# A change to a kernel

A Trainium2 kernel in raw Bass. Each change is traced through the code before it is run; then its result is given, and at the end why.

## The inputs

From the reference program:

~~~python
kernel_name = 'mk_seq_postln_d2_jaxref_r8_f2ff04'
~~~

The reference program's inputs, by name, type and shape:

~~~text
L0_attn_x: float32 [2, 1024, 128]
L0_attn_Wq: float32 [128, 128]
L0_attn_bq: float32 [128]
L0_attn_Wk: float32 [128, 128]
L0_attn_bk: float32 [128]
L0_attn_Wv: float32 [128, 1024]
L0_attn_bv: float32 [1024]
L0_attn_gamma: float32 [128]
L0_attn_beta: float32 [128]
L0_ffn_w1_w: float32 [512, 128]
L0_ffn_w1_s: float32 [512]
L0_ffn_w2_w: float32 [512, 128]
L0_ffn_w2_s: float32 [512]
L0_ffn_h1_w: float32 [512, 512]
L0_ffn_h1_s: float32 [512]
L0_ffn_h2_w: float32 [512, 512]
L0_ffn_h2_s: float32 [512]
L0_ffn_w3_w: float32 [128, 512]
L0_ffn_w3_s: float32 [128]
L1_attn_Wq: float32 [128, 128]
L1_attn_Wk: float32 [128, 128]
L1_attn_Wv: float32 [128, 128]
L1_attn_conv_q: float32 [128, 4]
L1_attn_conv_k: float32 [128, 4]
L1_attn_conv_v: float32 [128, 4]
L1_attn_Wb: float32 [128, 4]
L1_attn_fir_short: float32 [4, 32, 3]
L1_attn_fir_long: float32 [4, 32, 31]
L1_attn_Wg: float32 [128, 4]
L1_attn_bg: float32 [4]
L1_attn_Wl: float32 [128, 12]
L1_attn_bl: float32 [12]
L1_attn_log_temp: float32 [4]
L1_attn_rms_w: float32 [32]
L1_attn_Wo: float32 [128, 128]
L1_ffn_k0: bool [256, 512]
L1_ffn_k1: bool [512, 512]
L1_ffn_k2: bool [512, 128]
L1_ffn_s0: float32 []
L1_ffn_s1: float32 []
L1_ffn_s2: float32 []
~~~

## The kernel

This version passes the check below. Parts that the changes do not touch are left out, as marked.

~~~python
import concourse.bass as bass
from concourse import mybir
from contextlib import ExitStack
F32, F32R, BF16, U8 = mybir.dt.float32, mybir.dt.float32r, mybir.dt.bfloat16, mybir.dt.uint8
ALU = mybir.AluOpType
ACT = mybir.ActivationFunctionType
AX = mybir.AxisListType
P = 128
D = 128
B, S = 2, 1024
NT = B * S // P
GT = 512
GROUPS = B * S // GT
# ... lines 14 to 16 left out
SCORE_SCALE = float(DK0) ** -0.5
FH = 512
FB = FH // P
LN_EPS = 1e-5
C = 32
CONV, FIRS, FIRL = 4, 3, 31
# ... lines 23 to 41 left out
def program(nc, dr, out_dram, x_dram, q_scratch, k_scratch, ctx):
    def sb(name, shape, dt=F32):
        return ctx.enter_context(nc.sbuf_tensor(name, shape, dt))
    def sem(name):
        return ctx.enter_context(nc.semaphore(name))
    ps = ctx.enter_context(nc.psum_tensor("ps", [P, 8, 512], F32))
    X = sb("X", [P, NT, D])
    ident, ident_bf = sb("ident", [P, P]), sb("ident_bf", [P, P], BF16)
    neg_half = sb("neg_half", [P, 16])
    st6, mv, rs = sb("st6", [P, GROUPS, 4, 6]), sb("mv", [P, GROUPS, 4, 2]), sb("rs", [P, GROUPS, 4])
    xn = sb("xn", [P, 2, 4, P])
    eps_l2, eps_rms = sb("eps_l2", [P, 1]), sb("eps_rms", [P, 1])
    wqkv, wgates = sb("wqkv", [P, 3, P]), sb("wgates", [P, 20])
    prep = sb("prep", [P, 4 * P * CONV])
# ... lines 56 to 62 stand in the diff
    w4_in, wc_full_ready, wc_ready = sem("w4_in"), sem("wc_full_ready"), sem("wc_ready")
    W4_LOADS = 12
    CONVS = "kqv"
    ffn_weights = ExitStack()
# ... lines 67 to 77 left out
    def sb(name, shape, dt=F32):
        return sub.enter_context(nc.sbuf_tensor(name, shape, dt))
# ... lines 80 to 85 left out
    MAXB, RINGB, PVB = 0, 4, 7
# ... lines 87 to 116 left out
    def sb4(name, shape, dt=F32):
        return sub.enter_context(nc.sbuf_tensor(name, shape, dt))
    def sb_kept(name, shape, dt=F32):
        return ctx.enter_context(nc.sbuf_tensor(name, shape, dt))
# ... lines 121 to 127 stand in the diff
    vtok = sb4("vtok", [P, NT, P])
    sq = sb4("sq", [P, 2, GT])
    gates, mixw = sb4("gates", [P, NT, 8]), sb4("mixw", [P, NT, 12])
    gmax, gsum = sb4("gmax", [P, NT, 4]), sb4("gsum", [P, NT, 4])
    keep_local = sb4("keep_local", [P, NT, 4])
    wo1 = sb4("wo1", [P, P])
    oss, ors = sb4("oss", [P, GROUPS, 16]), sb4("ors", [P, GROUPS, 16])
    fir_s, fir_l = sb4("fir_s", [P, FIRS]), sb4("fir_l", [P, FIRL])
    rmsw, zero = sb4("rmsw", [P, 1]), sb4("zero", [P, 1])
    LIVE = NT * P + 2 * GT + NT * 32 + P + GROUPS * 32 + TAPS + 2
# ... lines 138 to 153 stand in the diff
    filtered_tok = filtered[:].rearrange("p k h (n g e) -> p k g n h e", n=4, g=4)
# ... lines 155 to 160 stand in the diff
        o = (4 * n + h) * 64
        return inv_flat[r, b].rearrange("p i e -> p (i e)")[:, o:o + 64]
    def rows(ap, g):
        return ap[:, GT * g:GT * g + GT]
    def v_rows(g):
        return vpad[:, g // 2, FIRL - 1 + GT * (g % 2):FIRL - 1 + GT * (g % 2) + GT]
    def heads(ap):
        return ap.rearrange("p (n h e) -> p n h e", h=4, e=C)
    def per_head(ap):
        return ap.rearrange("p n (h o) -> p n h o", o=1).broadcast_to([P, ap.shape[1], 4, C])
    FINAL = (0, 2, 1, 3)
    sub.close()
# ... lines 173 to 183 stand in the diff
    last_stage = ExitStack()
    def sb5(name, shape, dt=F32):
        return last_stage.enter_context(nc.sbuf_tensor(name, shape, dt))
    sb5("live", [P, LIVE])
# ... lines 188 to 198 stand in the diff
        def sem_first(name):
            first_sems.append(sem(name))
            return first_sems[-1]
        x_in = [sem_first(f"x_in{g}") for g in range(GROUPS)]
# ... lines 203 to 209 left out
        q_hi, k_hi, q_lo, k_lo, v_ready = sem_first("q_hi"), sem_first("k_hi"), sem_first("q_lo"), sem_first("k_lo"), sem_first("v_ready")
# ... lines 211 to 215 left out
        ring_psum, ring_done = sem_first("ring_psum"), sem_first("ring_done")
        pv_done, folded_ready, out_divided, out_added = sem_first("pv_done"), sem_first("folded_ready"), sem_first("out_divided"), sem_first("out_added")
# ... lines 218 to 252 left out
        def sem4(name, n=1):
            made = [next(again, None) or sem(f"{name}{i}") for i in range(n)]
            return made if n > 1 else made[0]
        rest_in, signs_in = sem4("rest_in"), sem4("signs_in")
        diag_ready, wo_scaled = sem4("diag_ready"), sem4("wo_scaled")
        xT_psum, xf_ready, xhi_ready, xlo_ready = sem4("x2T_psum"), sem4("xf_ready"), sem4("xhi_ready"), sem4("xlo_ready")
        conv_psum, silu_done = sem4("conv_psum"), sem4("silu_done4")
        gates_psum, gates_biased, gates_exp, beta_ready, mix_done = (sem4("gates_psum"), sem4("gates_biased"), sem4("gates_exp"),
                                                                     sem4("beta_ready"), sem4("mix_done"))
        sq_ready, ss_psum, ln_done, rn_ready, normed = (sem4("sq_ready"), sem4("ss_psum"), sem4("ln_done"), sem4("rn_ready"),
                                                        sem4("qk_normed"))
        vtok_psum, vtok_ready, ktok_psum, ktok_ready, vb_ready, kb_ready = (
            sem4("vtok_psum"), sem4("vtok_ready"), sem4("ktok_psum"), sem4("ktok_ready"), sem4("vb_ready", 2), sem4("kb_ready", 2))
        tri_psum, att_psum, tri_masked, att_ready, low_ready = (sem4("tri_psum"), sem4("att_psum"), sem4("tri_masked"),
                                                                sem4("att_ready"), sem4("low_ready", 2))
        low_stored, low_in, inv_ready, inv_stored, inv_in = (sem4("low_stored", 2), sem4("low_in", 2), sem4("inv_ready", 2),
                                                             sem4("inv_stored", 2), sem4("inv_in", 2))
# ... lines 270 to 275 stand in the diff
        local_ready = sem4("local_ready")
        blended, osq_ready, oss_ready, ors_ready, o_scaled = (sem4("blended"), sem4("osq_ready"), sem4("oss_ready"), sem4("ors_ready"),
                                                              sem4("o_scaled"))
# ... lines 279 to 289 stand in the diff
            for g in range(GROUPS):
                sp.dma_start(X[:, 4 * g:4 * g + 4, :], xg[:, 4 * g:4 * g + 4, :]).then_inc(x_in[g], 16)
            def store_q(g, rows, done):
                b, cols = g // 2, slice(GT * (g % 2), GT * (g % 2) + GT)
                sp.wait_ge(q_lo, g + 1)
                sp.dma_start(q_scratch[b, rows, 0:2, cols], qsp[g][rows].bitcast(F32)).then_inc(done, 16)
                sp.dma_start(q_scratch[b, rows, 2:3, cols], qsp[g][rows, 0:1].bitcast(F32)).then_inc(done, 16)
            def store_k(g, rows, done):
                b, cols = g // 2, slice(GT * (g % 2), GT * (g % 2) + GT)
                sp.wait_ge(k_lo, g + 1)
                sp.dma_start(k_scratch[b, rows, 1:3, cols], ksp[g][rows].bitcast(F32)).then_inc(done, 16)
                sp.dma_start(k_scratch[b, rows, 0:1, cols], ksp[g][rows, 0:1].bitcast(F32)).then_inc(done, 16)
# ... lines 302 to 324 left out
            for r in (48, 112):
                sp.dma_start(kst[r:r + 2, :, :].bitcast(F32), ones_row.rearrange("p (o t) -> p o t", o=1).broadcast_to([2, STACKS, S])).then_inc(ones_in, 16)
# ... lines 327 to 333 left out
            def load_ffn_weights(i):
                if i < 3:
                    o, name = ((W1, "w1"), (W2, "w2"))[i - 1]
                    sp.dma_start(w_raw[:, o:o + FH], dr[f"L0_ffn_{name}_w"]).then_inc(w_in, 16)
                elif i < 11:
                    o, name = ((WH1, "h1"), (WH2, "h2"))[(i - 3) // FB]
                    k = (i - 3) % FB
                    sp.dma_start(w_raw[:, o + FH * k:o + FH * k + FH], dr[f"L0_ffn_{name}_w"][P * k:P * k + P, :]).then_inc(w_in, 16)
# ... lines 342 to 344 left out
            for h in range(NH):
# ... lines 346 to 360 left out
                if h == 7:
                    for i, n in enumerate(CONVS):
                        sp.dma_start(wqkv[:, i, :], dr[f"L1_attn_W{n}"]).then_inc(w4_in, 16)
                        sp.dma_start(tap_rows[:, i, :], dr[f"L1_attn_conv_{n}"].rearrange("(o c) k -> o (c k)", o=1).broadcast_to([P, P * CONV])).then_inc(w4_in, 16)
# ... lines 365 to 368 left out
                if h == 8:
# ... lines 370 to 372 left out
                    for dst, name, n in ((gate_bias[:, 0:4], "bg", 4), (gate_bias[:, 4:16], "bl", 12), (temp[:], "log_temp", 4)):
                        sp.dma_start(dst, dr["L1_attn_" + name].rearrange("(o n) -> o n", o=1).broadcast_to([P, n])).then_inc(w4_in, 16)
# ... lines 375 to 384 left out
            sp.dma_start(k0[:], dr["L1_ffn_k0"].rearrange("(a p) n -> p a n", p=P)).then_inc(signs_in, 16)
            sp.dma_start(k1[:], dr["L1_ffn_k1"].rearrange("(a p) n -> p a n", p=P)).then_inc(signs_in, 16)
            sp.dma_start(k2[:], dr["L1_ffn_k2"].rearrange("(a p) n -> p a n", p=P)).then_inc(signs_in, 16)
            for i in range(3):
                sp.dma_start(s_in[:, i:i + 1], dr[f"L1_ffn_s{i}"].rearrange("(o n) -> o n", o=1).broadcast_to([P, 1])).then_inc(signs_in, 16)
            for b in range(B):
                sp.wait_ge(low_ready[b], 2)
                for h in range(4):
                    sp.dma_start(low_dram[b, h].rearrange("n c t e -> (c t) n e"), low[:, h, 8 * b:8 * b + 8, :]).then_inc(low_stored[b], 16)
# ... lines 394 to 417 stand in the diff
                n, m = j + 1, C - 1 - j
                part = prod[:, b, 0:n, 0:m]
                link(engine.tensor_tensor(part, lp[:, b, j + 1:C, j:j + 1].rearrange("p i o -> p o i").broadcast_to([P, n, m]),
                                          tp[:, b, 0:n, j:j + 1].broadcast_to([P, n, m]), ALU.mult))
                ins = engine.tensor_tensor(tp[:, b, 0:n, j + 1:C], tp[:, b, 0:n, j + 1:C], part, ALU.subtract)
                if j < C - 2:
                    link(ins)
                else:
                    ins.then_inc(inv_ready[b], 1)
# ... lines 427 to 429 left out
        def times_beta(engine, eng, g):
            for i, ready, done in ((0, vtok_ready, vb_ready), (1, ktok_ready, kb_ready)):
                eng.wait_ge(ready, g + 1)
# ... lines 433 to 438 left out
        def triangles_times_beta(engine, eng, g):
            eng.wait_ge(tri_masked, g + 1)
# ... lines 441 to 446 left out
        def _(act):
            def split_x1(g):
                act.wait_ge(x1T_psum, g + 1)
                nc.scalar.copy(x1t_hi[:], ps[:, 1, :]).then_inc(x1T_hi, 1)
            def silus(g):
                for o in range(FB):
# ... lines 453 to 455 left out
                    nc.scalar.activation(hf[:, o, :], ps[:, o, :], ACT.Silu, scale=ffn_scale[:, 0, o:o + 1]).then_inc(gate_silu, 1)
            def gated_hi(g):
                for o in range(FB):
                    act.wait_ge(h_ready, 4 * g + o + 1)
                    nc.scalar.copy(h2_hi[:, 0, o, :], hf[:, o, :]).then_inc(hi2_ready, 1)
            def gelu(g, layer, o):
                act.wait_ge(hid2_psum, 8 * g + 4 * (layer - 1) + o + 1)
                act.wait_ge(lo2_ready, 12 * g + 4 * (layer - 1) + o + 1)
                bank, scale = ps[:, 4 * (layer - 1) + o, :], ffn_scale[:, 1 + layer, o:o + 1]
                nc.scalar.activation(hf[:, o, :], bank, ACT.Gelu, scale=scale)
                nc.scalar.activation(h2_hi[:, layer, o, :], bank, ACT.Gelu, scale=scale).then_inc(hi2_ready, 1)
            def scale_y2(g):
# ... lines 468 to 470 left out
                nc.scalar.activation(y2_feat[:], ps[:, 7, :], ACT.Copy, scale=w3s[:, 0:1]).then_inc(y2_scaled, 1)
            def load_x(g):
# ... lines 473 to 475 left out
                nc.scalar.copy(xf[:], ps[:, 0, :]).then_inc(xf_ready, 1)
                cols = slice(CONV - 1 + GT * (g % 2), CONV - 1 + GT * (g % 2) + GT)
                nc.scalar.copy(x_hi[:, g // 2, cols], ps[:, 0, :]).then_inc(xhi_ready, 1)
            def norms(g, i):
# ... lines 480 to 482 left out
                nc.scalar.activation(rn[:, i, :], ps[:, (3, 2)[i], :], ACT.Ln, bias=eps_l2[:, 0:1]).then_inc(ln_done, 1)
                act.wait_ge(ln_done, 2 * g + i + 1)
                nc.scalar.activation(rn[:, i, :], rn[:, i, :], ACT.Exp, scale=-0.5).then_inc(rn_ready, 1)
            def vtok_copy(g):
                act.wait_ge(vtok_psum, g + 1)
                nc.scalar.copy(vtok[:, 4 * g:4 * g + 4, :].rearrange("p n d -> p (n d)"), ps[:, 0, :]).then_inc(vtok_ready, 1)
# ... lines 489 to 509 left out
            def leading_k(g):
                act.wait_ge(k_psum, g + 1)
                nc.scalar.activation(ksp[g][:, 0, :], ps[:, K_BANK[g], :], ACT.Identity, bias=bk[:, 0:1]).then_inc(k_hi, 1)
# ... lines 513 to 521 left out
            nc.scalar.copy(bv_all[:], ps[:, BV_BANK, 0:P]).then_inc(bv_spread, 1)
# ... lines 523 to 530 left out
            for i, unit in enumerate(ring_order):
                act.wait_ge(ring_psum, i + 1)
                if unit[0] == "shift":
# ... lines 534 to 536 left out
                    nc.scalar.copy(shift_sb[:, u % 2, :], ps[0:8, RINGB + i % RING, 0:P]).then_inc(ring_done, 1)
                else:
                    _, u, t = unit
# ... lines 540 to 542 left out
                    nc.scalar.activation(prob[:, n % PROBS, GT * (t % 2):GT * (t % 2) + GT], ps[:, RINGB + i % RING, :], ACT.Exp,
                                         scale=SCORE_SCALE).then_inc(ring_done, 1)
                    if (u, t) == (24, 7):
                        act.wait_ge(w4_in, 16 * W4_LOADS)
                        nc.scalar.activation(temp[:], temp[:], ACT.Exp, scale=-1.0).then_inc(temp_exp, 1)
# ... lines 548 to 565 left out
            for g in range(GROUPS):
# ... lines 567 to 577 left out
                    ktok_copy(g - 1)
                act.wait_ge(gates_biased, g + 1)
                nc.scalar.preload_act_table_set("natural_log_exp_and_others")
                nc.scalar.activation(gates[:, 4 * g:4 * g + 4, :], gates[:, 4 * g:4 * g + 4, :], ACT.Exp, scale=-1.0)
# ... lines 582 to 591 stand in the diff
                    nc.scalar.copy(filtered[:, k, h, :], ps[:, FIR_BANK[k] + h, :]).then_inc(fir_copied, 1)
            def copy_filtered_tokens(k):
                for h in range(4):
                    act.wait_ge(fir_tok_psum, 4 * (1 - k) + h + 1)
                    nc.scalar.copy(filtered[:, k, h, :], ps[:, FIR_BANK[k] + h, :]).then_inc(fir_tok_ready, 1)
# ... lines 597 to 616 stand in the diff
                if i >= 2:
                    act.wait_ge(oss_ready, i - 1)
                nc.scalar.activation(osq[:, i % 2, :], blend[:, FINAL[i], :], ACT.Square).then_inc(osq_ready, 1)
            def norms_of_o(i):
                g = FINAL[i]
                act.wait_ge(oss_ready, i + 1)
                nc.scalar.activation(ors[:, g, :], oss[:, g, :], ACT.Ln, scale=1.0 / C, bias=eps_rms[:, 0:1]).then_inc(ln_done, 1)
                act.wait_ge(ln_done, 2 * GROUPS + i + 1)
                nc.scalar.activation(ors[:, g, :], ors[:, g, :], ACT.Exp, scale=-0.5).then_inc(ors_ready, 1)
            def load_oT(i):
# ... lines 627 to 629 left out
                nc.scalar.copy(oT[:, i % 2, :], ps[:, OT_BANK, :]).then_inc(oT_ready, 1)
            def transposed(i):
                act.wait_ge(x3T_psum, i + 1)
                nc.scalar.activation(xt_hi, ps[:, X3T_BANK[i], :], ACT.Copy, scale=s_sign[:, 0:1]).then_inc(x3T_hi, 1)
# ... lines 634 to 637 left out
            def scale_y5(i):
# ... lines 639 to 641 left out
                nc.scalar.activation(y_feat[:], ps[:, 7, :], ACT.Copy, scale=s_out[:, 2:3]).then_inc(y5_scaled, 1)
# ... lines 643 to 673 left out
        def _(pool):
# ... lines 675 to 718 left out
            def split_weights(i):
                cols = slice(512 * i, 512 * i + 512)
# ... lines 721 to 731 left out
            def split_convolved(i):
                pool.wait_ge(wc_full_ready, i + 1)
                nc.gpsimd.tensor_copy(wc_hi[:, i], wc_full).then_inc(wc_ready, 1)
                pool.wait_ge(wc_ready, 2 * i + 1)
                nc.gpsimd.tensor_tensor(wc_lo[:, i], wc_full, wc_hi[:, i].bitcast(F32), ALU.subtract).then_inc(wc_ready, 1)
# ... lines 737 to 791 left out
            nc.gpsimd.memset(tT1[:], 0.0).then_inc(tT_zeroed, 1)
# ... lines 793 to 795 left out
            nc.gpsimd.tensor_tensor(fir_diag[:, 0:FIRL, :], eye.broadcast_to([P, FIRL, C]),
                                    fir_l[:].rearrange("p (t o) -> p t o", o=1).broadcast_to([P, FIRL, C]), ALU.mult)
            nc.gpsimd.tensor_tensor(fir_diag[:, FIRL:TAPS, :], eye.broadcast_to([P, FIRS, C]),
                                    fir_s[:].rearrange("p (t o) -> p t o", o=1).broadcast_to([P, FIRS, C]), ALU.mult).then_inc(diag_ready, 1)
            nc.gpsimd.tensor_scalar(wo1[:], wo1[:], rmsw[:, 0:1], None, ALU.mult).then_inc(wo_scaled, 1)
            for g in range(2):
# ... lines 802 to 808 stand in the diff
            link(nc.gpsimd.tensor_tensor(s_out[:, 0:2], s_in[:, 0:2], s_sign[:, 0:2], ALU.mult))
            link(nc.gpsimd.tensor_scalar(s_out[:, 2:3], s_in[:, 2:3], 8.0, None, ALU.mult))
# ... lines 811 to 833 stand in the diff
                nc.gpsimd.tensor_tensor(v4, v4, filtered_tok[:, 1, g], ALU.add).then_inc(local_ready, 1)
            def rstd(i, stats, mvt, rst, ready):
                g = FINAL[i]
                pool.wait_ge(stats, i + 1)
                link(nc.gpsimd.tensor_scalar(rst[:, g, :], mvt[:, g, :, 1], LN_EPS, None, ALU.add))
# ... lines 839 to 845 left out
        def _(dve):
# ... lines 847 to 862 left out
            def split_x1(g):
                dve.wait_ge(x1T_hi, g + 1)
                nc.vector.tensor_tensor(x1t_lo[:], ps[:, 1, :], x1t_hi[:].bitcast(F32), ALU.subtract).then_inc(x1T_lo, 1)
            def gate_up(g, o):
                dve.wait_ge(gate_silu, 4 * g + o + 1)
                dve.wait_ge(up_psum, 4 * g + o + 1)
                nc.vector.scalar_tensor_tensor(hf[:, o, :], ps[:, 4 + o, :], ffn_scale[:, 1, o:o + 1], hf[:, o, :],
                                               ALU.mult, ALU.mult).then_inc(h_ready, 1)
            def rest(g, layer, o):
                dve.wait_ge(hi2_ready, 12 * g + 4 * layer + o + 1)
                nc.vector.tensor_tensor(h2_lo[:, layer, o, :], hf[:, o, :], h2_hi[:, layer, o, :].bitcast(F32), ALU.subtract).then_inc(lo2_ready, 1)
            def add_y(g):
                dve.wait_ge(y2T_psum, g + 1)
                x4 = X[:, 4 * g:4 * g + 4, :].rearrange("p n d -> p (n d)")
                nc.vector.tensor_tensor(x4, x4, ps[:, 7, :], ALU.add).then_inc(y2_added, 1)
            def split_x(g):
                dve.wait_ge(xhi_ready, g + 1)
                cols = slice(CONV - 1 + GT * (g % 2), CONV - 1 + GT * (g % 2) + GT)
                nc.vector.tensor_tensor(x_lo[:, g // 2, cols], ps[:, 0, :], x_hi[:, g // 2, cols].bitcast(F32), ALU.subtract).then_inc(xlo_ready, 1)
            def square(g, i):
# ... lines 883 to 886 left out
                nc.vector.tensor_tensor(sq[:, i, :], t, t, ALU.mult).then_inc(sq_ready, 1)
            def normalise(g, i):
                dve.wait_ge(rn_ready, 2 * g + i + 1)
                t = rows((ks, qs)[i], g)
                nc.vector.tensor_tensor(t, t, rn[:, i, :], ALU.mult).then_inc(normed, 1)
            def gate_logits(g):
# ... lines 893 to 895 left out
                bias = gate_bias[:].rearrange("p (o e) -> p o e", o=1)
# ... lines 897 to 971 left out
            def row_max(u, j):
# ... lines 973 to 976 left out
                pair = ps[:, MAXB + 2 * (s % 2):MAXB + 2 * (s % 2) + 2, :].rearrange("p c t -> p (c t)")
# ... lines 978 to 1086 left out
            nc.vector.tensor_tensor(logits, logits, gs.rearrange("p (a o) -> p a o", o=1).broadcast_to([P, 4 * NT, 3]),
                                    ALU.mult).then_inc(mix_done, 1)
            invert(nc.vector, dve, link, 1)
            def transitions(b):
                dve.wait_ge(mg_psum, b + 1)
                def product(c, a):
                    pair = ps[:, MG_BANK[b] + 2 * (c // 2):MG_BANK[b] + 2 * (c // 2) + 2, :].rearrange("p k (n x) -> p (k n) x", x=4 * C)
                    o = 2 * C * a + C * (c % 2)
                    return pair[:, :, o:o + C]
                for c in range(4):
                    last = nc.vector.tensor_tensor(mt[:, b, c], eye32[:].rearrange("p (o e) -> p o e", o=1).broadcast_to([P, 8, C]),
                                                   product(c, 0), ALU.subtract)
                last.then_inc(m_ready, 1)
                for c in range(4):
                    q = qs[:, S * b:S * b + S].rearrange("p (n c t) -> p c n t", n=8, c=4)[:, c]
                    last = nc.vector.tensor_tensor(q, q, product(c, 1), ALU.subtract)
                last.then_inc(g_ready, 1)
            def weigh(i):
                g = FINAL[i]
                n4 = slice(4 * g, 4 * g + 4)
                for k in range(2):
# ... lines 1108 to 1122 stand in the diff
                for a in range(2):
                    src = ps[:, 4 + 2 * (i // 2):6 + 2 * (i // 2), 256 * a + P * (i % 2):256 * a + P * (i % 2) + P]
                    last = nc.vector.tensor_tensor(heads(blend[:, g, :])[:, :, 2 * a:2 * a + 2, :], src.rearrange("p k (n e) -> p n k e", e=C),
                                                   per_head(gates[:, 4 * g:4 * g + 4, 4:8])[:, :, 2 * a:2 * a + 2, :], ALU.mult)
                last.then_inc(gated, 1)
            def blend_local(i):
# ... lines 1129 to 1131 left out
                nc.vector.tensor_tensor(blend[:, g, :], blend[:, g, :], vtok[:, 4 * g:4 * g + 4, :].rearrange("p n d -> p (n d)"), ALU.add).then_inc(blended, 1)
            def sum_squares(i):
                g = FINAL[i]
                dve.wait_ge(osq_ready, i + 1)
                nc.vector.tensor_reduce(oss[:, g, :], osq[:, i % 2, :].rearrange("p (a e) -> p a e", e=C), AX.X, ALU.add).then_inc(oss_ready, 1)
            def scale_o(i):
# ... lines 1138 to 1140 left out
                nc.vector.tensor_tensor(b3, b3, ors[:, g, :].rearrange("p (a o) -> p a o", o=1).broadcast_to([P, 16, C]), ALU.mult).then_inc(o_scaled, 1)
            def add_y4(i):
# ... lines 1143 to 1145 left out
                nc.vector.tensor_tensor(x4, x4, ps[:, Y4_BANK, :], ALU.add).then_inc(y4_added, 1)
# ... lines 1147 to 1166 left out
            def transposed(i):
                dve.wait_ge(x3T_hi, i + 1)
                nc.vector.scalar_tensor_tensor(xt_lo, ps[:, X3T_BANK[i], :], s_sign[:, 0:1], xt_hi.bitcast(F32), ALU.mult, ALU.subtract).then_inc(x3T_lo, 1)
            def rests(i, layer, blocks):
                for o in blocks:
                    dve.wait_ge(hi_ready, 8 * i + 4 * layer + o + 1)
                    nc.vector.scalar_tensor_tensor(h_lo[:, layer, o, :], ps[:, 4 * layer + o, :], 0.0, h_hi[:, layer, o, :].bitcast(F32),
                                                   ALU.max, ALU.subtract).then_inc(lo_ready, 1)
            def add_y5(i):
# ... lines 1176 to 1178 left out
                nc.vector.tensor_tensor(x4, x4, ps[:, 6, :], ALU.add).then_inc(y5_added, 1)
# ... lines 1180 to 1183 left out
            dve.wait_ge(b_ready, B)
            for j in range(STEPS):
                added = bc[:, :, j % 4, j // 4, :]
                if j == 0:
                    nc.vector.tensor_copy(state[:, 1], added).then_inc(state_ready, 1)
                else:
                    dve.wait_ge(state_psum, j)
                    nc.vector.tensor_tensor(state[:, j + 1], ps[:, j % 2, 0:B * C].rearrange("p (b e) -> p b e", b=B), added,
                                            ALU.add).then_inc(state_ready, 1)
# ... lines 1193 to 1253 left out
        def _(pe):
# ... lines 1255 to 1318 left out
            def conv(g, i):
# ... lines 1320 to 1325 left out
                bank = ps[:, (1, 2, 1)[i], :]
                for t in range(CONV):
                    cols = slice(GT * (g % 2) + t, GT * (g % 2) + t + GT)
# ... lines 1329 to 1427 left out
            def row_scores(u, j):
# ... lines 1429 to 1434 left out
                bank = MAXB + 2 * (s % 2)
# ... lines 1436 to 1557 left out
            def filter_values(k, taps):
                for t in taps:
                    for i in range(16):
                        h, g = i % 4, (i + i // 4) % 4
                        f = slice(32 * h, 32 * h + 32)
                        off = GT * (g % 2) + (0, FIRL - FIRS)[k] + t
                        last = nc.tensor.matmul(ps[32 * g:32 * g + 32, FIR_BANK[k] + h, :], fir_diag[f, (0, FIRL)[k] + t, :], vpad[f, g // 2, off:off + GT],
                                                start=(t == 0), stop=(t == (FIRL, FIRS)[k] - 1), skip_group_check=True)
                return last
            def filtered_to_tokens(k):
                for h in range(4):
                    pe.wait_ge(fir_copied, 4 * (1 - k) + h + 1)
                    for n in range(4):
# ... lines 1571 to 1581 stand in the diff
            def pair(p):
                return slice(64 * p, 64 * p + 64)
            def times_inverse(b):
                pe.wait_ge(inv_in[b], 4 * 16)
                pe.wait_ge(vb_ready[b], 2)
                pe.wait_ge(kb_ready[b], 2)
                for n in range(8):
# ... lines 1589 to 1609 stand in the diff
                            last = nc.tensor.matmul(ps[32 * h:32 * h + 32, MG_BANK[b] + 2 * p + n // 4, 4 * C * (n % 4):4 * C * (n % 4) + 4 * C],
                                                    uw(b, r, n, h)[:, 32:64], kd[b][r, n, h].rearrange("p a d e -> p (a d e)"), start=True, stop=True)
                last.then_inc(mg_psum, 1)
# ... lines 1613 to 1643 stand in the diff
                return ps[32 * c:32 * c + 32, bank, cols]
            def outputs(n, i):
                for b in range(B):
                    for h in range(4):
                        f, c = slice(32 * h, 32 * h + 32), (h + i) % 4
# ... lines 1649 to 1651 left out
            pe.wait_ge(g_ready, B)
            pe.wait_ge(m_ready, B)
            pe.wait_ge(b_ready, B)
# ... lines 1655 to 1672 left out
            for j in range(1, STEPS):
                n, c = j // 4, j % 4
                pe.wait_ge(state_ready, j)
                for b in range(B):
                    for h in range(4):
# ... lines 1678 to 1685 stand in the diff
                    last.then_inc(o_piece, 1)
                if j == 26:
                    o_to_features(0, (0, 1))
# ... lines 1689 to 1731 left out
                for n in range(4):
                    last = nc.tensor.transpose(ps[:, 6, P * n:P * n + P], y_feat[:, P * n:P * n + P], ident[:])
                last.then_inc(y5T_psum, 1)
# ... lines 1735 to 1741 stand in the diff
                    y_to_tokens(i - 1)
                hidden(i, 1)
                if i == 1:
# ... lines 1745 to 1787 left out
~~~

## The check

Each version is built for the chip and then run in the instruction-level simulator with its race detector on. The run must end, and the outputs must be finite and agree with the reference within bounds. A version can fail by a data race, a semaphore race, a deadlock, NaN or inf, wrong values, a read of memory that it has not written, or a refusal by the build. The simulator fills memory that was never written with NaN and refuses most reads of bytes that still belong to an earlier tile.

## Change 1, to the kernel above

~~~diff
--- before.py
+++ after.py
@@ -56,7 +56,8 @@
     tap_rows = prep[:, 0:3 * P * CONV].rearrange("p (i c) -> p i c", i=3)
     wc_full = prep[:, 3 * P * CONV:].rearrange("p (k c) -> p k c", k=CONV)
     bc = prep[:].rearrange("p (b c n e) -> p b c n e", b=B, c=4, n=8)
-    wc_hi, wc_lo = sb("wc_hi", [P, 3, CONV, P], F32R), sb("wc_lo", [P, 3, CONV, P], F32R)
+    wc_parts = sb("wc_parts", [P, 2, 3, CONV, P], F32R)
+    wc_hi, wc_lo = wc_parts[:, 0], wc_parts[:, 1]
     gate_bias, temp = sb("gate_bias", [P, 16]), sb("temp", [P, 4])
     head_ones, eye32 = sb("head_ones", [P, P]), sb("eye32", [P, C])
     low_mask, up_mask = sb("low_mask", [P, C]), sb("up_mask", [P, C])
@@ -121,7 +122,7 @@
     k0, k1, k2 = sb_kept("k0", [P, 2, FH], U8), sb_kept("k1", [P, FB, FH], U8), sb_kept("k2", [P, FB, D], U8)
     sw0 = sb_kept("sw0", [P, FH], F32R)
     s_in, s_out, s_sign = sb_kept("s_in", [P, 3]), sb_kept("s_out", [P, 3]), sb_kept("s_sign", [P, 2])
-    s_twice = sb_kept("s_twice", [P, 1])
+    s_twice, s_neg = sb_kept("s_twice", [P, 1]), sb_kept("s_neg", [P, 2])
     XCOLS = S + CONV - 1
     TAPS = FIRL + FIRS
     STEPS = 31
@@ -138,16 +139,17 @@
     inv_flat = sb4("inv_flat", [P, B, 3, C * C])
     tT0 = sb4("tT0", [P, 32, 2 * C])
     fir_diag = sb4("fir_diag", [P, TAPS, C])
-    mt = sb4("mt", [P, B, 4, 8, C])
+    mt = tT0[:].rearrange("p a x -> p (a x)").rearrange("p (b c n e) -> p b c n e", b=B, c=4, n=8)
     state = sb4("state", [P, 33, B, C])
     filtered = sb4("filtered", [P, 2, 4, GT])
     ka = sb4("ka", [P, NT, 4, 2, C])
     vk = sb4("vk", [P, NT, 4, 2, C])
     low = sb4("low", [P, 4, NT, C])
+    sb4("below_x4", [P, 2 * S])
     xf = sb4("xf", [P, GT])
     x_hi, x_lo = sb4("x_hi4", [P, B, XCOLS], F32R), sb4("x_lo4", [P, B, XCOLS], F32R)
+    kq = sb4("kq", [P, 2, B * S])
     vpad = sb4("vpad", [P, B, S + FIRL - 1])
-    kq = sb4("kq", [P, 2, B * S])
     ks, qs = kq[:, 0, :], kq[:, 1, :]
     rn = xn[:].rearrange("p a n d -> p a (n d)")
     lp, tp, prod = (inv_flat[:, :, i].rearrange("p b (i e) -> p b i e", i=C) for i in range(3))
@@ -155,6 +157,7 @@
     blend = low[:].rearrange("p h (a n) e -> p (h a) (n e)", a=1)
     osq, oT = (vk[:, 8 * i:8 * i + 4].rearrange("p n h a e -> p (n h a e)").rearrange("p (i t) -> p i t", i=2) for i in range(2))
     mv3, st63, rs3 = mv, st6, rs
+    u_blocks = low[:].rearrange("p h n e -> p (h n e)").rearrange("p (n h d e) -> p n h d e", n=8, h=4, d=2)
     low_dram = nc.dram_tensor("low_dram", (B, 4, 8, 4, C, C), F32, kind="Internal").ap()
     inv_dram = nc.dram_tensor("inv_dram", (B, 4, 8, 4, C, C), F32, kind="Internal").ap()
     def uw(b, r, n, h):
@@ -173,11 +176,10 @@
     blocks = ExitStack()
     def sb_blocks(name, shape, dt=F32):
         return blocks.enter_context(nc.sbuf_tensor(name, shape, dt))
-    sb_blocks("below_state", [P, LIVE + 6 * C * C + 2 * C * C + TAPS * C + 2 * C * C])
+    sb_blocks("below_state", [P, LIVE + 6 * C * C + 2 * C * C + TAPS * C])
     tT1 = sb_blocks("tT1", [P, 32, 2 * C])
-    sb_blocks("below_x", [P, B * C + 4 * S + 4 * S + 4 * S + 2 * S + GT])
+    sb_blocks("below_kd", [P, B * C + 4 * S + 4 * S + 4 * S + 2 * S])
     kd0 = sb_blocks("kd0", [P, 8, 4, 2, 2, C])
-    sb_blocks("below_v", [P, 4 * XCOLS - 4 * S])
     kd1 = sb_blocks("kd1", [P, 8, 4, 2, 2, C])
     blocks.close()
     tT, kd = (tT0, tT1), (kd0, kd1)
@@ -188,11 +190,11 @@
     h_hi, h_lo = sb5("h_hi5", [P, 2, FB, GT], F32R), sb5("h_lo5", [P, 2, FB, GT], F32R)
     y_feat = sb5("y_feat5", [P, GT])
     mv4, st64, rs4 = sb5("mv4", [P, GROUPS, 4, 2]), sb5("st64", [P, GROUPS, 4, 6]), sb5("rs4", [P, GROUPS, 4])
-    x_hi_flat, x_lo_flat = x_hi[:].rearrange("p b c -> p (b c)"), x_lo[:].rearrange("p b c -> p (b c)")
-    sw1 = x_hi_flat[:, 0:FB * FH].rearrange("p (k n) -> p k n", k=FB)
-    sw2 = x_lo_flat[:, 0:FB * D].rearrange("p (k n) -> p k n", k=FB)
+    x_lo_flat, wc_flat = x_lo[:].rearrange("p b c -> p (b c)"), wc_parts[:].rearrange("p a i k c -> p (a i k c)")
+    sw1 = wc_flat[:, 0:FB * FH].rearrange("p (k n) -> p k n", k=FB)
+    sw2 = wc_flat[:, FB * FH:FB * FH + FB * D].rearrange("p (k n) -> p k n", k=FB)
     xt_hi, xt_lo = x_lo_flat[:, GT:2 * GT], x_lo_flat[:, 2 * GT:3 * GT]
-    FIR_BANK, MG_BANK = (4, 0), (4, 0)
+    FIR_BANK, UW_BANK, MG_BANK, B_BANK = (0, 4), (4, 0), (0, 4), (4, 0)
     OT_BANK, Y4_BANK, X3T_BANK = 2, 3, (2, 1, 1, 1)
     with nc.Block() as block:
         first_sems = []
@@ -270,6 +272,7 @@
         tT_zeroed, state_zeroed, kd_zeroed, kd_in = sem4("tT_zeroed"), sem4("state_zeroed"), sem4("kd_zeroed", 2), sem4("kd_in", 2)
         fir_psum, fir_copied, fir_tok_psum, fir_tok_ready = sem4("fir_psum"), sem4("fir_copied"), sem4("fir_tok_psum"), sem4("fir_tok_ready")
         weighted = sem4("weighted")
+        low_zeroed, u_placed = sem4("low_zeroed"), sem4("u_placed")
         uw_psum, uw_ready, mg_psum, m_ready, g_ready, b_psum, b_ready = (
             sem4("uw_psum"), sem4("uw_ready"), sem4("mg_psum"), sem4("m_ready"), sem4("g_ready"), sem4("b_psum"), sem4("b_ready"))
         state_psum, state_ready, o_begun, o_psum = sem4("state_psum"), sem4("state_ready"), sem4("o_begun"), sem4("o_psum")
@@ -279,11 +282,14 @@
         oT_psum, oT_ready, y_psum, stats_ready, rstd_ready, x3_ready = (
             sem4("oT_psum"), sem4("oT_ready"), sem4("y4_psum"), sem4("ln3_stats"), sem4("ln3_rstd"), sem4("x3_ready"))
         o_piece, gated, y4_added = sem4("o_piece"), sem4("o_gated"), sem4("y4_added")
-        signs_ready = sem4("signs_ready")
+        signs_ready, scalars_ready = sem4("signs_ready"), sem4("scalars_ready")
         x3T_psum, x3T_hi, x3T_lo = sem4("x3T_psum"), sem4("x3T_hi"), sem4("x3T_lo")
         hid_psum, hi_ready, lo_ready = sem4("hid5_psum", 2), sem4("h5_hi_ready"), sem4("h5_lo_ready")
         y5_psum, y5_scaled, y5T_psum, y5_added = sem4("y5_psum"), sem4("y5_scaled"), sem4("y5T_psum"), sem4("y5_added")
         stats5_ready, rstd5_ready, out_ready, stored = sem4("ln4_stats"), sem4("ln4_rstd"), sem4("out_ready"), sem4("stored")
+        def inverse_of_chunk(b, c):
+            r = slice(32 * c, 32 * c + 32)
+            return tT[b][r, :, C * (c % 2):C * (c % 2) + C], inv_dram[b].rearrange("h n c e i -> c e (h n) i")[c]
         @block.sync
         def _(sp):
             xg = x_dram.rearrange("(n p) d -> p n d", p=P)
@@ -394,24 +400,40 @@
                 sp.wait_ge(low_stored[b], 64)
                 sp.dma_start(lp[:, b], low_dram[b].rearrange("h n c t e -> (h n c) t e")).then_inc(low_in[b], 16)
             sp.wait_ge(tT_zeroed, 1)
-            for b in range(B):
+            def place_keys(b):
                 sp.wait_ge(kd_zeroed[b], 1)
                 sp.wait_ge(ktok_ready, 2 * b + 2)
                 sp.wait_ge(att_ready, 2 * b + 2)
                 for c in range(4):
                     r = slice(32 * c, 32 * c + 32)
                     sp.dma_start(kd[b][r, :, :, :, c % 2, :], ka[r, 8 * b:8 * b + 8]).then_inc(kd_in[b], 16)
+            def store_inverse(b):
                 sp.wait_ge(inv_ready[b], 1)
                 sp.dma_start(inv_dram[b].rearrange("h n c e i -> (h n c) e i"), tp[:, b]).then_inc(inv_stored[b], 16)
                 sp.wait_ge(inv_stored[b], 16)
-                for c in range(4):
-                    r = slice(32 * c, 32 * c + 32)
-                    sp.dma_start(tT[b][r, :, C * (c % 2):C * (c % 2) + C], inv_dram[b].rearrange("h n c e i -> c e (h n) i")[c]).then_inc(inv_in[b], 16)
+            place_keys(0)
+            place_keys(1)
+            store_inverse(0)
+            for c in (0, 1):
+                sp.dma_start(*inverse_of_chunk(0, c)).then_inc(inv_in[0], 16)
+            store_inverse(1)
+            for c in (0, 1):
+                sp.dma_start(*inverse_of_chunk(1, c)).then_inc(inv_in[1], 16)
             out_tiles = out_dram.rearrange("(n p) d -> p n d", p=P)
             for i, g in enumerate(FINAL):
                 sp.wait_ge(out_ready, i + 1)
                 sp.dma_start(out_tiles[:, 4 * g:4 * g + 4, :], X[:, 4 * g:4 * g + 4, :]).then_inc(stored, 16)
             sp.wait_ge(stored, 16 * GROUPS)
+        def place_u(engine_copy, eng, b, chunks):
+            eng.wait_ge(uw_ready, 4 * b + 4)
+            eng.wait_ge(low_zeroed, 1)
+            if b == 1:
+                eng.wait_ge(b_psum, 1)
+            for c in chunks:
+                r = slice(32 * c, 32 * c + 32)
+                u = inv_flat[r, b].rearrange("p i e -> p (i e)")[:, 0:2048].rearrange("p (a x) -> p a x", x=2 * C)[:, :, 0:C]
+                last = engine_copy(u_blocks[r].rearrange("p n h d e -> p (n h) d e")[:, :, c % 2, :], u)
+            last.then_inc(u_placed, 1)
         def invert(engine, eng, link, b):
             eng.wait_ge(low_in[b], 16)
             for j in range(C - 1):
@@ -582,10 +604,12 @@
                 nc.scalar.activation(mixw[:, 4 * g:4 * g + 4, :], mixw[:, 4 * g:4 * g + 4, :], ACT.Exp).then_inc(gates_exp, 1)
                 norms(g, 0)
                 norms(g, 1)
+            def clear_keys(b):
+                nc.scalar.copy(kd[b][:].rearrange("p n h a d e -> p (n h a d e)"), zero[:].broadcast_to([P, 32 * 4 * C])).then_inc(kd_zeroed[b], 1)
             vtok_copy(GROUPS - 1)
+            act.wait_ge(tT_zeroed, 1)
+            clear_keys(0)
             ktok_copy(GROUPS - 1)
-            act.wait_ge(tT_zeroed, 1)
-            nc.scalar.copy(kd0[:].rearrange("p n h a d e -> p (n h a d e)"), zero[:].broadcast_to([P, 32 * 4 * C])).then_inc(kd_zeroed[0], 1)
             def copy_filtered(k):
                 act.wait_ge(fir_psum, 2 - k)
                 for h in range(4):
@@ -597,20 +621,35 @@
             def copy_uw(b):
                 act.wait_ge(uw_psum, b + 1)
                 for k in range(4):
-                    last = nc.scalar.copy(inv_flat[:, b].rearrange("p i e -> p (i e)")[:, 512 * k:512 * k + 512], ps[:, k, :])
-                last.then_inc(uw_ready, 1)
+                    nc.scalar.copy(inv_flat[:, b].rearrange("p i e -> p (i e)")[:, 512 * k:512 * k + 512],
+                                   ps[:, UW_BANK[b] + k, :]).then_inc(uw_ready, 1)
             def copy_b(b):
                 act.wait_ge(b_psum, b + 1)
                 for c in range(4):
-                    last = nc.scalar.copy(bc[:, b, c].rearrange("p n e -> p (n e)"), ps[:, c, 0:256])
+                    pair_banks = ps[:, B_BANK[b] + 2 * (c // 2):B_BANK[b] + 2 * (c // 2) + 2, 0:256]
+                    last = nc.scalar.copy(bc[:, b, c].rearrange("p (k n) e -> p k n e", k=2),
+                                          pair_banks.rearrange("p k (n d e) -> p k n d e", d=2, e=C)[:, :, :, c % 2, :])
                 last.then_inc(b_ready, 1)
+            def half_of_inverse(b):
+                act.wait_ge(inv_stored[b], 16)
+                for c in (2, 3):
+                    act.dma_start(*inverse_of_chunk(b, c)).then_inc(inv_in[b], 16)
             copy_filtered(1)
+            clear_keys(1)
             copy_filtered_tokens(1)
+            act.wait_ge(scalars_ready, 1)
+            for k in range(FB):
+                nc.scalar.activation(sw1[:, k, :], k1[:, k, :], ACT.Identity, scale=s_twice[:, 0:1], bias=s_neg[:, 0:1])
+            nc.scalar.activation(sw2, k2[:], ACT.Identity, scale=2.0, bias=s_neg[:, 1:2]).then_inc(signs_ready, 1)
+            half_of_inverse(0)
             copy_filtered(0)
+            copy_filtered_tokens(0)
             copy_uw(0)
-            copy_filtered_tokens(0)
+            place_u(nc.scalar.copy, act, 0, (0, 1))
+            half_of_inverse(1)
             copy_b(0)
             copy_uw(1)
+            place_u(nc.scalar.copy, act, 1, (0, 1))
             copy_b(1)
             def squares(i):
                 act.wait_ge(blended, i + 1)
@@ -802,7 +841,6 @@
                 pool.wait_ge(beta_ready, g + 1)
                 times_beta(nc.gpsimd, pool, g)
                 triangles_times_beta(nc.gpsimd, pool, g)
-            invert(nc.gpsimd, pool, link, 0)
             pool.wait_ge(signs_in, 16 * 6)
             link(nc.gpsimd.tensor_scalar(s_sign[:, 0:2], s_in[:, 0:2], 0.0, 2.0, ALU.is_ge, ALU.mult))
             link(nc.gpsimd.tensor_scalar(s_sign[:, 0:2], s_sign[:, 0:2], -1.0, None, ALU.add))
@@ -811,23 +849,23 @@
             link(nc.gpsimd.tensor_tensor(s_out[:, 2:3], s_out[:, 2:3], s_out[:, 0:1], ALU.mult))
             link(nc.gpsimd.tensor_tensor(s_out[:, 2:3], s_out[:, 2:3], s_out[:, 1:2], ALU.mult))
             link(nc.gpsimd.tensor_scalar(s_twice[:], s_sign[:, 1:2], 2.0, None, ALU.mult))
-            pool.wait_ge(fir_psum, 2)
-            nc.gpsimd.memset(kd1[:], 0.0).then_inc(kd_zeroed[1], 1)
+            link(nc.gpsimd.memset(s_neg[:], -1.0))
+            nc.gpsimd.tensor_tensor(s_neg[:, 0:1], s_neg[:, 1:2], s_sign[:, 1:2], ALU.mult).then_inc(scalars_ready, 1)
+            invert(nc.gpsimd, pool, link, 0)
+            for b in range(B):
+                pool.wait_ge(low_stored[b], 64)
+            nc.gpsimd.memset(low[:], 0.0).then_inc(low_zeroed, 1)
             pool.wait_ge(mix_done, 1)
+            pool.wait_ge(g_ready, 1)
             for g in FINAL:
                 last = nc.gpsimd.tensor_tensor(vtok[:, 4 * g:4 * g + 4, :].rearrange("p n (h e) -> p n h e", h=4),
                                                vtok[:, 4 * g:4 * g + 4, :].rearrange("p n (h e) -> p n h e", h=4),
                                                per_head(mixw[:, 4 * g:4 * g + 4, 0:12:3]), ALU.mult)
             link(last)
+            pool.wait_ge(uw_psum, B)
+            nc.gpsimd.memset(state[:, 0], 0.0).then_inc(state_zeroed, 1)
+            pool.wait_ge(g_ready, 2)
             for i, g in enumerate(FINAL):
-                if i == 2:
-                    pool.wait_ge(uw_psum, B)
-                    nc.gpsimd.memset(state[:, 0], 0.0).then_inc(state_zeroed, 1)
-                    pool.wait_ge(o_begun, 1)
-                    for k in range(FB):
-                        last = nc.gpsimd.tensor_scalar(sw1[:, k, :], k1[:, k, :], s_twice[:, 0:1], s_sign[:, 1:2], ALU.mult, ALU.subtract)
-                    last.then_inc(signs_ready, 1)
-                    nc.gpsimd.tensor_scalar(sw2, k2[:], 2.0, -1.0, ALU.mult, ALU.add).then_inc(signs_ready, 1)
                 v4 = vtok[:, 4 * g:4 * g + 4, :].rearrange("p n (h e) -> p n h e", e=C)
                 pool.wait_ge(weighted, i + 1)
                 link(nc.gpsimd.tensor_tensor(v4, v4, filtered_tok[:, 0, g], ALU.add))
@@ -1108,15 +1146,17 @@
                     part = filtered_tok[:, k, g]
                     last = nc.vector.tensor_tensor(part, part, per_head(mixw[:, n4, 2 - k:12:3]), ALU.mult)
                 last.then_inc(weighted, 1)
-            dve.wait_ge(signs_in, 16 * 6)
-            nc.vector.tensor_tensor(sw0[:], k0[:, 0, :], k0[:, 1, :], ALU.subtract)
+            place_u(nc.vector.tensor_copy, dve, 0, (2, 3))
+            transitions(0)
             dve.wait_ge(fir_tok_ready, 8)
             weigh(0)
             weigh(1)
-            transitions(0)
+            place_u(nc.vector.tensor_copy, dve, 1, (2, 3))
+            transitions(1)
+            dve.wait_ge(signs_in, 16 * 6)
+            nc.vector.tensor_tensor(sw0[:], k0[:, 0, :], k0[:, 1, :], ALU.subtract)
             weigh(2)
             weigh(3)
-            transitions(1)
             def blend_global(i):
                 g = FINAL[i]
                 dve.wait_ge(o_psum, i // 2 + 1)
@@ -1571,11 +1611,11 @@
                         last = nc.tensor.transpose(ps[:, FIR_BANK[k] + h, P * n:P * n + P], filtered[:, k, h, P * n:P * n + P], ident[:])
                     last.then_inc(fir_tok_psum, 1)
             pe.wait_ge(diag_ready, 1)
+            pe.wait_ge(att_ready, GROUPS)
+            filter_values(1, range(FIRS)).then_inc(fir_psum, 1)
             pe.wait_ge(ktok_ready, GROUPS)
             pe.wait_ge(ln_done, 2 * GROUPS)
             pe.wait_ge(gates_biased, GROUPS)
-            filter_values(1, range(FIRS)).then_inc(fir_psum, 1)
-            pe.wait_ge(att_ready, GROUPS)
             filter_values(0, range(8))
             filtered_to_tokens(1)
             filter_values(0, range(8, FIRL)).then_inc(fir_psum, 1)
@@ -1589,21 +1629,22 @@
                     for h in range(4):
                         for p in range(2):
                             r = pair(p)
-                            last = nc.tensor.matmul(ps[r, n // 2, (4 * (n % 2) + h) * 64:(4 * (n % 2) + h) * 64 + 64], tT[b][r, 8 * h + n, :],
+                            last = nc.tensor.matmul(ps[r, UW_BANK[b] + n // 2, (4 * (n % 2) + h) * 64:(4 * (n % 2) + h) * 64 + 64], tT[b][r, 8 * h + n, :],
                                                     vk[r, 8 * b + n, h].rearrange("p a e -> p (a e)"), start=True, stop=True)
                 last.then_inc(uw_psum, 1)
             def inputs_of_state(b):
-                pe.wait_ge(uw_ready, b + 1)
+                pe.wait_ge(u_placed, 2 * b + 2)
                 for n in range(8):
-                    for i in range(16):
-                        c, h = i % 4, (i + i // 4) % 4
-                        r = slice(32 * c, 32 * c + 32)
-                        last = nc.tensor.matmul(ps[32 * h:32 * h + 32, c, C * n:C * n + C], ka[r, 8 * b + n, h, 0, :], uw(b, r, n, h)[:, 0:32],
-                                                start=True, stop=True)
+                    for p in range(2):
+                        r = pair(p)
+                        for h in range(4):
+                            last = nc.tensor.matmul(ps[32 * h:32 * h + 32, B_BANK[b] + 2 * p + n // 4, 2 * C * (n % 4):2 * C * (n % 4) + 2 * C],
+                                                    ka[r, 8 * b + n, h, 0, :], u_blocks[r, n, h].rearrange("p d e -> p (d e)"), start=True, stop=True)
                 last.then_inc(b_psum, 1)
             def transition_products(b):
                 pe.wait_ge(kd_in[b], 4 * 16)
                 for n in range(8):
+                    pe.wait_ge(uw_ready, 4 * b + n // 2 + 1)
                     for p in range(2):
                         r = pair(p)
                         for h in range(4):
@@ -1613,31 +1654,33 @@
             def o_place(b, n, h):
                 o = 256 * (h // 2) + P * b + C * (n % 4)
                 return 4 + 2 * (n // 4) + h % 2, slice(o, o + C)
-            def begin_outputs(b):
-                for n in range(8):
-                    for h in range(4):
-                        bank, cols = o_place(b, n, h)
-                        for p in range(2):
-                            r = pair(p)
-                            last = nc.tensor.matmul(ps[r, bank, cols], kd[b][r, n, h, 1].rearrange("p d e -> p (d e)"), uw(b, r, n, h)[:, 0:32],
-                                                    start=(b == 0 and n % 4 == 0 and h < 2), stop=False, skip_group_check=True)
-                last.then_inc(o_begun, 1)
+            def begin_outputs(b, n, pairs_of_heads=(0, 1)):
+                for h in range(2 * pairs_of_heads[0], 2 * pairs_of_heads[-1] + 2):
+                    bank, cols = o_place(b, n, h)
+                    for p in range(2):
+                        r = pair(p)
+                        last = nc.tensor.matmul(ps[r, bank, cols], kd[b][r, n, h, 1].rearrange("p d e -> p (d e)"), uw(b, r, n, h)[:, 0:32],
+                                                start=(b == 0 and n % 4 == 0 and h < 2), stop=False, skip_group_check=True)
+                return last
             pe.wait_ge(fir_tok_ready, 4)
+            pe.wait_ge(signs_ready, 1)
+            for _ in range(4):
+                nc.tensor.matmul(ps[:, 7, :], sw1[:, 0, 0:P], sw1[:, 1, :], start=True, stop=True)
+            filtered_to_tokens(0)
             times_inverse(0)
-            filtered_to_tokens(0)
-            inputs_of_state(0)
             pe.wait_ge(fir_tok_ready, 8)
             transition_products(0)
-            pe.wait_ge(b_ready, 1)
-            times_inverse(1)
+            inputs_of_state(0)
             pe.wait_ge(m_ready, 1)
             pe.wait_ge(g_ready, 1)
-            begin_outputs(0)
+            times_inverse(1)
+            pe.wait_ge(b_ready, 1)
+            transition_products(1)
             inputs_of_state(1)
-            pe.wait_ge(b_ready, 2)
-            transition_products(1)
-            begin_outputs(1)
-            pe.wait_ge(o_begun, B)
+            pe.wait_ge(m_ready, 2)
+            pe.wait_ge(g_ready, 2)
+            for n in range(4):
+                begin_outputs(0, n)
             pe.wait_ge(state_zeroed, 1)
             def o_region(b, n, c, h):
                 bank, cols = o_place(b, n, h)
@@ -1678,8 +1721,19 @@
                         f = slice(32 * h, 32 * h + 32)
                         last = nc.tensor.matmul(ps[f, j % 2, C * b:C * b + C], mt[f, b, c, n, :], state[f, j, b, :], start=True, stop=True)
                 last.then_inc(state_psum, 1)
+                if j == 4:
+                    pe.wait_ge(o_begun, 1)
+                if j == 20:
+                    pe.wait_ge(o_begun, 2)
                 if n >= 1:
                     last = outputs(n - 1, c)
+                if 1 <= j < 4:
+                    for t in ((0, 1), (2,), (3,))[j - 1]:
+                        begun = begin_outputs(1, t)
+                if 4 <= j < 20:
+                    begun = begin_outputs(c // 2, 3 + n, (c % 2,))
+                if j == 3 or j == 19:
+                    begun.then_inc(o_begun, 1)
                 if j == 19:
                     last.then_inc(o_psum, 1)
                 if j == 30:
@@ -1735,7 +1789,7 @@
             project(1, (0, 1, 2, 3))
             x3_transposes(0)
             first(0)
-            pe.wait_ge(signs_ready, 2)
+            pe.wait_ge(signs_ready, 1)
             for i in range(GROUPS):
                 hidden(i, 0)
                 if i >= 1:
~~~

### Trace

1. Hunks in order.
- `wc_parts` joins `wc_hi` and `wc_lo`; `s_neg` is added.
- `mt` becomes a view of `tT0`. `below_x4` (2S words) is added. `kq` moves ahead of `vpad`. `u_blocks` is a view of `low`.
- The offsets of `tT1`, `kd0` and `kd1` change. `sw1`/`sw2` move to `wc_flat`.
- Banks become FIR (0,4), UW (4,0), MG (0,4), B (4,0).
- New semaphores are `low_zeroed`, `u_placed` and `scalars_ready`.
- Inverse loads are split over SP and ACT. `place_u`, `clear_keys` and `half_of_inverse` are new.
- The sign weights move from Pool to ACT, and Pool clears `low`.
- DVE and PE are reordered, and `begin_outputs` is spread over the state loop.

2. Addresses, in words after LIVE: `inv_flat` 0-6144, `tT0` 6144-8192, `fir_diag` (34*32=1088) to 9280, `state` (2112) to 11392, `filtered` to 15488, `ka` to 19584, `vk` to 23680, `low` to 25728. Then `below_x4` ends at 27776, `xf` at 28288, `x_hi` (2054) at 30342, `x_lo` at 32396, `kq` at 36492, then `vpad`. `tT1` sits at 9280-11328, inside `state`. `below_kd` is 64+14S=14400, so `kd0` is 25728-29824 and `kd1` is 29824-33920. `kd1` therefore covers 1524 words of `ks` but neither `qs` nor `vpad`. The removed `mt` and the added `below_x4` are both 2048 words, so `xf`, `x_hi` and `x_lo` keep their offsets after LIVE.

3. Does `clear_keys(1)` overwrite `ks` too early? It follows `copy_filtered(1)`, whose wait is `fir_psum` 1. PE gives that after `pe.wait_ge(att_ready, GROUPS)` and after its own earlier reads of `ks`; the Trainium skill's TensorE page says matmuls complete in program order. The convolutions reading `x_lo` are earlier too. This closes. `clear_keys(0)` covers `xf` and 1536 words of `x_hi`. ACT has passed `gates_biased` 4, the norms of group 3 and the `vtok_psum` wait, so gates and convolutions are finished as far as the printed lines show.

4. FIR banks. `filter_values(1)` now writes banks 4-7 after `att_ready`, and `filter_values(0)` writes 0-3 after `ktok_ready`, `ln_done` and `gates_biased`. The waits were swapped with the banks. The bank numbers of the triangle products are in left-out lines.

5. Sign weights. `sw1`=2048 and `sw2`=512 words total 2560, within 3072 of `wc_parts`. Pool waits `signs_in` 96, forms `s_neg[:,1]`=-1 with a link, then `s_neg[:,0]`=-sign, and increments `scalars_ready`. ACT computes 2s*k-s and 2k-1, the old values. Convolutions that read `wc_parts` precede `fir_tok_psum` on PE. The dummy matmuls into bank 7 wait `fir_tok_ready` 4 (bank 7 copied out) and `signs_ready` 1 (`sw1` written). Both operands are F32R, and `times_inverse(0)` then starts its own groups.

6. Inverse loads. Each `inv_in[b]` receives two increments of 16 from SP and two from ACT, and PE waits 64. Only the full sum passes, so completion order does not matter. Both queues wait `inv_stored[b]` 16 before reading `inv_dram`.

7. Can SP deadlock at `place_keys(1)` before `store_inverse(0)`? `kd_zeroed[1]` needs ACT past `copy_filtered(1)`, which needs PE past `att_ready` and `diag_ready`; neither needs an inverse. ACT later waits `scalars_ready`, which Pool gives before `invert(…, 0)`. Pool's invert needs `low_in[0]`, issued by SP earlier. No cycle.

8. First block. PE: tokens(0), `times_inverse(0)` into 4-7, then `transition_products(0)` into 0-3 after `fir_tok_ready` 8. For n=0 it waits `uw_ready` 1, for n=7 4; offset (4n+h)*64 lies in 512-word piece n//2. This agrees. `copy_uw(0)` overwrites `lp` and `tp`, whose store ended before the `inv_in` loads.

9. `place_u`. `low` is 2048 words = 8*4*2*32. Pool clears it after both `low_stored` reach 64, so the DMA reads are over. Chunk c fills d=c%2 on partitions 32c, leaving the other half zero. Could `u_placed` 2 be reached by the wrong increments? Both second-block copies wait `b_psum` 1, which itself needs `u_placed` 2, so no. `inputs_of_state` has K=64, N=64; d selects chunk 2p+d, and `copy_b` reads 4*2*32=256 columns from two banks with `c % 2`. Row tiles p=0 and p=1 use different banks, as the PSUM rule demands. Correct.

10. Banks afterwards. B(0) writes 4-7 only after `u_placed` 2, hence after `copy_uw(0)`. `times_inverse(1)` writes 0-3 after `m_ready` and `g_ready` 1. `transition_products(1)` writes 4-7 after `b_ready` 1. B(1) writes 0-3 after `u_placed` 4. `begin_outputs(0, n)` writes 4-5 after `g_ready` 2. All closed.

11. `mt` over `tT0`: `transitions(0)` waits `mg_psum` 1, after PE's `times_inverse(0)`. No later load goes to `tT0`. The last stage puts layer 1 of `h_lo` at 6144-8192, exactly `mt`. Its writer `rests(i, 1)` waits `hi_ready`, which for block `o` follows `hidden(i, o)`, placed after the state loop on PE. Closed by PE order.

12. State loop. j=1..3 give `begin_outputs(1, 0..3)` in banks 4-5; j=3 increments `o_begun`, and j=4 waits 1 before `outputs(0, 0)`. That wait also separates different row tiles in one bank. For j=4: b=0, n=4, heads 0-1, with start on banks 6 and 7. j=5: heads 2-3 without start. j=6,7: b=1. j=19: b=1, n=7, heads 2-3, increment to 2. j=20 waits 2 before `outputs(4, 0)`. All 64 (b, n, h) places are covered, and start always comes first. DVE reads banks 4-5 after `o_psum` 1 while j=19's begin writes 6-7: no collision.

13. Late reads of `kd1` and `uw`. `xt_hi`/`xt_lo` overlap `kd1`, but they follow x3 transposes, later on PE. `blend` overlaps `u_blocks`, read last before the loop. `inv_flat` is reused only by the late hidden buffers.

14. `state[:, 0]` over `tT1` waits `uw_psum` 2. Pool's `g_ready` waits need DVE, which needs `low_zeroed` (given earlier), ACT and PE; PE's `state_zeroed` wait comes after `g_ready` 2. DVE and ACT run `place_u(1)` after `copy_b(0)`. No cycle.

15. Open: `tT1`, `filtered`, `ka`, `vk`, `low`, `kq` and `vpad` change addresses relative to first-stage tensors. The waits before Pool's early clears and the padding writes are in left-out lines, as is the semaphore recycling shifted by three names. Nothing printed shows a fault.

16. The riskiest new access is the clear of `kd1` over `ks`, closed by `fir_psum` 1 standing behind PE's last reads. Next is `mt` on `tT0`, closed by `mg_psum`. No certain fault was found; the forecast is a pass, with residual risk in the moved addresses.

Verdict before the run: it passes the check (chance of passing: 72 in 100).

### Result

The version failed with a data race.

~~~text
RaceCondition: Single-core race (core 0)
WRITE(low) without proper synchronization with prior op WRITE(kd0) which is Activation instruction #466, but this WRITE is only synchronized with Activation instructions through #464.
Prior Instruction I-1520 : ACT TensorCopy wait:S[ring_done]>=1 out=[dt.float32@kd0_set:[[4096, 128], [1, 4096]]] in=[dt.float32@zero_set:[[1, 128], [0, 4096]]]  update:S[folded_ready]++1
Current Instruction I-3269 : DVE TensorTensor wait:S[v_ready]>=4 out=[dt.float32@low_set+384:[[2048, 128], [512, 4], [1, 128]]] in=[dt.float32@ps_set+2048:[[4096, 128], [512, 4], [64, 4], [1, 32]], dt.float32@low_mask_set:[[32, 128], [0, 4], [0, 4], [1, 32]]] op=AluOpType.mult  update:S[splits_stored0]++1
~~~

## Trying a fix

ACT's clear of `kd0` and DVE's later write of `low` share bytes. That write starts at 384 and ends at 384 + 3 * 512 + 127 = 2047, the last word of `low`. Step 2 puts the end of `low` and the start of `kd0` both at 25728 after LIVE, but LIVE merely adds sizes. `fir_s`, `fir_l`, `rmsw` and `zero` (3, 31, 1, 1 words) are separate tensors; each is likely rounded up, so the real `low` ends higher. With 8-word rounding they take 56 words, not 36; one LIVE block rounds 3876 to 3880 against 3896. The new `below_kd` dropped GT, the cushion of `xf`. `tT1` likewise now begins inside the tail of `fir_diag`. A repair must reproduce the real prefix; mirroring its pieces needs no known unit, and suits `sb5` too.

~~~diff
--- before.py
+++ after.py
@@ -177,5 +177,7 @@
     def sb_blocks(name, shape, dt=F32):
         return blocks.enter_context(nc.sbuf_tensor(name, shape, dt))
-    sb_blocks("below_state", [P, LIVE + 6 * C * C + 2 * C * C + TAPS * C])
+    for i, n in enumerate((LIVE - TAPS - 2, FIRS, FIRL, 1, 1)):
+        sb_blocks(f"live_blocks{i}", [P, n])
+    sb_blocks("below_state", [P, 6 * C * C + 2 * C * C + TAPS * C])
     tT1 = sb_blocks("tT1", [P, 32, 2 * C])
     sb_blocks("below_kd", [P, B * C + 4 * S + 4 * S + 4 * S + 2 * S])
@@ -187,5 +189,6 @@
     def sb5(name, shape, dt=F32):
         return last_stage.enter_context(nc.sbuf_tensor(name, shape, dt))
-    sb5("live", [P, LIVE])
+    for i, n in enumerate((LIVE - TAPS - 2, FIRS, FIRL, 1, 1)):
+        sb5(f"live_last{i}", [P, n])
     h_hi, h_lo = sb5("h_hi5", [P, 2, FB, GT], F32R), sb5("h_lo5", [P, 2, FB, GT], F32R)
     y_feat = sb5("y_feat5", [P, GT])
~~~

The five pieces repeat the small tensors in allocation order, and all other sizes up to `low` are multiples of 32 words. So `tT1` should start where `fir_diag` ends and `kd0` where `low` ends. The last-stage buffers move up by the same few words, and `kd1` still ends before `qs`. The risk is a second fault behind this one, in the moved addresses or the reordered engines; it leaves a pass more likely than not. Chance of passing: 70 in 100.

The patched version passed the check.

The run confirms that the repeated prefix removes the reported overlap; it prints no address, so the rounding unit stays unknown. No run tested the `sb5` hunk or the guard of `tT1` against `fir_diag` by itself, and the patched version was not run on a chip. The patch cures the fault by placement, adds no wait, and keeps `kd0` on `below_x4`, `xf` and `x_hi`. It gives up only those few shared words. The sentence "A repair must reproduce the real prefix" is too strict: fillers long enough to keep `tT1` clear of `fir_diag` and `kd0` clear of `low` would serve as well.

## Why change 1 failed

Two tensors may share bytes only where each write of a shared byte is ordered against every access of it through the other tensor, and overwrites no value still to be read. `clear_keys(0)` waits for `tT_zeroed`, not for the triangles, so its target must lie clear of `low`. The message names the two tensors. The pieces of the patch still sum to `LIVE` (3840 + 3 + 31 + 1 + 1 = 3876), so its pass shows that the rounding of the pieces, not their sum, made the overlap.

In the passing kernel `kd0` began nominally at `x_hi`, 512 words past the end of `low`, so the drift fell on the tail of `xf`.

A chip with this layout would be harmed: the late zeros can erase triangle values, and `memset(low[:], 0.0)` can erase placed keys (not run).

The trace in hindsight. Step 2 went wrong. It ended `low` at 25728 and put "`kd0` is 25728-29824", taking touching ends as disjoint. It assumed that one filler of `LIVE` words occupies as much as fourteen separate tensors, three of them of 1 or 3 words.

Step 3 checked that clear against `xf` and `x_hi` only; by its own addresses, `kd0` starts at the end of `low` and spans `below_x4` as well. Step 9's "leaving the other half zero" and step 15's "Nothing printed shows a fault" rest on the same sum. So does step 11's "exactly `mt`": `sb5("live", [P, LIVE])` has the same drift, though the order by PE that step 11 gives does not depend on it. Step 16 called the clear of `kd1` over `ks` the riskiest new access; the clear of `kd0`, with no margin to `low` and no wait for its writers, was the one that failed.

Step 2 likely missed `tT1` too: Pool fills `fir_diag` after `memset(tT1[:], 0.0)`, so tap values would stand where `tT1` needs zeros (not run). In the patched version the repeated prefix places `tT1` as well.

To carry over. When a change places an alias by a filler that sums many small tensors, look at the margin to each live neighbour in the rounded layout. A margin of zero words is safe if the filler is rounded as the tensors that it stands for are, as in the patch. Otherwise the shared bytes need every use ordered, with no value overwritten before its last read; one wait between the two first writes would not give that here.
